# A change to a kernel

A Trainium2 kernel in raw Bass. Each change is traced through the code before it is run; then its result is given, and at the end why.

## The inputs

From the reference program:

~~~python
kernel_name = 'mk_vit_tower_d1_tok_img1024_r4_7b8331'
~~~

The reference program's inputs, by name, type and shape:

~~~text
x: float32 [8, 512, 256, 4]
L0_tok_weight: float32 [256, 4]
L0_tok_weighted_sum: float32 [256, 256]
L0_attn_qkv_w: float32 [768, 256]
L0_attn_qkv_b: float32 [768]
L0_attn_out_w: float32 [256, 256]
L0_attn_out_b: float32 [256]
L0_ffn_Wg: float32 [256, 8]
L0_ffn_bg: float32 [8]
L0_ffn_W1: float32 [8, 256, 1024]
L0_ffn_b1: float32 [8, 1024]
L0_ffn_W2: float32 [8, 1024, 256]
L0_ffn_b2: float32 [8, 256]
~~~

## The kernel

This version passes the check below. Parts that the changes do not touch are left out, as marked.

~~~python
from contextlib import ExitStack
import concourse.bass as bass
from concourse import mybir
F32 = mybir.dt.float32
F32R = mybir.dt.float32r
F16 = mybir.dt.float16
I32 = mybir.dt.int32
ALU = mybir.AluOpType
ACT = mybir.ActivationFunctionType
AX = mybir.AxisListType
P = 128
BATCHES = 8
TOKENS = 512
TT = TOKENS // P
D = 256
DK = D // P
TAPS = 4
XK = D * TAPS // P
HEADS = 16
HD = D // HEADS
GROUPS = HEADS // 4
QKV = 3 * D
EXPERTS = 8
HIDDEN = 1024
HM = HIDDEN // P
CHUNKS = EXPERTS * HM
LAG = 3
HBUFS = 4
UNITS = GROUPS * TT
LN_EPS = 1e-5
NORM_EPS = 1e-12
SCORE_SCALE = HD ** -0.5
ONE_BITS = 127 << 23
EXPONENT = 0x7F800000
RSQRT_GUESS = 0x5F3759DF
TOP = 2.0 ** 14
FLOOR = 2.0 ** -40
def attention_order(alone=False):
    steps = []
    for t in range(TT):
        steps += [(MIX[t - 1] - 0.05 if t else 0.3, "split", t), (MIX[t], "mix", t),
                  (9.0 + 1.5 * t, "ln1_turn", t), (10.55 + 1.5 * t, "qkv", t), (10.6 + 1.5 * t, "rotate", t),
                  (UNIT[max(t - 1, 0)] + 0.1 * min(t, 1), "unit", t), (UNIT[t] + 0.3, "stack", t)]
    steps += [(6.8, "ln1", 0), (15.7, "qk_norm", 0), (24.0, "out_bias", 0)]
    if alone:
        early = ["mix_weights 0", "split_half 0", "mix_weights 1", "split_half 1", "split 1", "split 2", "mix 0",
                 "split 3", "mix 1", "projections 0", "ln1_half 0", "mix 2", "mix 3", "ln1_turn 0", "ln1_turn 1",
                 "ln1_half 1", "qkv 0", "rotate 0", "ln1_turn 2", "qkv 1", "rotate 1", "ln1_turn 3", "qkv 2",
                 "rotate 2", "qkv 3", "rotate 3", "qk_norm 0", "unit 0", "unit 1", "stack 0", "unit 2", "stack 1",
                 "unit 3", "stack 2", "stack 3", "projections 1", "out_bias 0"]
        steps = [(0.1 * k, name.split()[0], int(name.split()[1])) for k, name in enumerate(early)]
    first = 25.6
    for n in range(2 * UNITS):
        steps.append((first + PACE * n, "scores", n))
    for u in range(UNITS):
        steps.append((first + PACE * min(2 * u + 3, 2 * UNITS) + 1e-6, "weigh", u))
    for g in range(GROUPS):
        steps += [(first + PACE * (8 * (g + 1) + 1) + 0.15, "out_copy", g),
                  (first + PACE * (8 * (g + 1) + 3) + 0.2, "out_turn", g)]
    tail = first + PACE * (2 * UNITS + 4) + 1
    for t in range(TT):
        steps += [(tail + t, "att_turn", t), (tail + t + 1.1, "project", t), (tail + 7.6 + 0.8 * t, "ln2_turn", t),
                  (tail + 8.5 + 0.8 * t, "logits", t)]
    steps += [(tail + 5.2, "ln2", 0), (tail + 11.2, "gates", 0), (tail + 12.7, "gates_turn", 0),
              (tail + 13.7, "bias2", 0)]
    steps.sort(key=lambda s: s[0])
    return steps
PACE = 0.66
MIX = [2.1, 3.5, 4.9, 6.3]
UNIT = [19.1, 20.0, 20.9, 21.8]
PIECES = 4
def bodies():
    attention = attention_order()
    prep = [(0.4 + 0.9 * p, "parts", PIECES + p) for p in range(PIECES)]
    for e in range(2, EXPERTS):
        start = HM * (e - 1)
        early = (-4.0, -2.3, 0.9, 2.3, 3.1, 3.9, 4.7)
        late = (0.2, 1.2, 3.6, 4.3, 5.0, 5.8, 6.6)
        stages = [("maxima", 2 * e), ("maxima", 2 * e + 1), ("scales", e)]
        stages += [("parts", PIECES * e + p) for p in range(PIECES)]
        prep += [(start + at, *stage) for at, stage in zip(early if e == 2 else late, stages)]
    def merge(waiting, done=0):
        waiting, order = sorted(waiting, key=lambda s: s[0]), []
        for c in range(CHUNKS + LAG):
            if c < CHUNKS:
                if c >= done:
                    order.append(("f1", c))
                while waiting and waiting[0][0] < c + 0.5:
                    order.append(waiting.pop(0)[1:])
            else:
                while waiting:
                    order.append(waiting.pop(0)[1:])
            if c >= LAG:
                order.append(("f2", c - LAG))
                if (c - LAG) % HM == HM - 1:
                    order.append(("acc", (c - LAG) // HM))
            while waiting and waiting[0][0] < c + 1:
                order.append(waiting.pop(0)[1:])
        return order
    between = {("scores", 3): [("maxima", 0), ("maxima", 1), ("reduce", 0), ("scales", 0)],
               ("scores", 7): [("parts", 0)], ("scores", 11): [("parts", 1)],
               ("scores", 15): [("parts", 2)], ("scores", 19): [("parts", 3)],
               ("scores", 31): [("maxima", 2), ("maxima", 3), ("reduce", 1), ("scales", 1)],
               ("logits", TT - 1): [("f1", 0)],
               ("gates", 0): [("f1", 1)]}
    first = []
    for step in attention_order(alone=True):
        first += [step[1:]] + between.get(step[1:], [])
    return first, merge(attention + prep, done=2), merge(attention), merge([])
def exps_first(order):
    order = list(order)
    for k in range(len(order) - 1):
        if order[k][0] == "f1" and order[k + 1][0] == "scores":
            order[k], order[k + 1] = order[k + 1], order[k]
    return order
class Signal:
    def __init__(self, sem, per_batch):
        self.sem, self.per_batch = sem, per_batch
    def at(self, batch, count):
        return batch * self.per_batch + count
def wait(eng, signal, batch, count):
    value = signal.at(batch, count)
    if not (isinstance(value, int) and value <= 0):
        eng.wait_ge(signal.sem, value)
class Chain:
    def __init__(self, sem):
        self.sem, self.count = sem, 0
    def link(self, eng, ins):
        ins.then_inc(self.sem, 1)
        self.count += 1
        eng.wait_ge(self.sem, self.count)
def build(nc, x_t, mix_w, mix_sum_t, qkv_w_t, qkv_b, out_w_t, out_b, gate_w, gate_b, w1, b1_t, w2, b2,
          rope_cos, rope_sin, unit, out):
    first_order, second_order, merged, last_order = bodies()
    w1_parts = nc.dram_tensor("w1_parts", [EXPERTS, P, 2, DK, HIDDEN], F16, kind="Internal").ap()
    maxima_rows = nc.dram_tensor("maxima_rows", [EXPERTS - 2, P, 3], F32, kind="Internal").ap()
    w2_parts = nc.dram_tensor("w2_parts", [EXPERTS, P, 2, HM, D], F16, kind="Internal").ap()
    with ExitStack() as ctx:
        def sb(name, shape, dt=F32):
            return ctx.enter_context(nc.sbuf_tensor(name, shape, dt))
        def bank(name):
            return ctx.enter_context(nc.psum_tensor(name, [P, 512], F32))
        def two_banks(name):
            return ctx.enter_context(nc.psum_tensor(name, [P, 2, 512], F32))
        def sem(name):
            return ctx.enter_context(nc.semaphore(name))
        def signal(name, per_batch):
            return Signal(sem(name), per_batch)
        ident = sb("ident", [P, P])
        mix = sb("mix", [P, 2, XK, D], F32R)
        qkvw = sb("qkvw", [P, 2, DK, QKV], F32R)
        outw = sb("outw", [P, 2, DK, D], F32R)
        qkvb = sb("qkvb", [P, QKV])
        outb = sb("outb", [P, D])
        gatew = sb("gatew", [P, DK, EXPERTS])
# ... lines 156 to 163 left out
        unscale = sb("unscale", [P, EXPERTS])
        raw = sb("raw", [P, 4096])
        w1s = [sb(f"w1s{i}", [P, 2, DK, HIDDEN], F16) for i in range(2)]
        w2s = [sb(f"w2s{i}", [P, 2, HM, D], F16) for i in range(2)]
        xraw = [sb(f"xraw{i}", [P, XK, P]) for i in range(2)]
        resid = sb("resid", [P, TT, D])
# ... lines 170 to 174 left out
        tmp_b = sb("tmp_b", [P, 2 * D])
        stack = sb("stack", [P, 2, HEADS, 4, HD], F16)
        qt = sb("qt", [P, HEADS // 2, TOKENS], F16)
        kt = sb("kt", [P, HEADS // 2, TOKENS], F16)
# ... lines 179 to 185 left out
        units_at = probs[1]
        stacks = [stack, probs[1][:, 2:4, :].rearrange("p j t -> p (j t)").bitcast(F16)
                  .rearrange("p (a h s d) -> p a h s d", a=2, h=HEADS, s=4)]
        squares = [probs[0][:, t, :] for t in range(TT)]
# ... lines 190 to 237 left out
        set_hi = sem("set_hi")
        set_lo = sem("set_lo")
        raw_in = [sem(f"raw_in{i}") for i in range(2)]
        maxima = sem("maxima")
        maxima_all = sem("maxima_all")
        maxima_out = sem("maxima_out")
        maxima_in = sem("maxima_in")
        scales = sem("scales")
        scale_v = Chain(sem("scale_v"))
        parts_hi = sem("parts_hi")
# ... lines 248 to 303 left out
        def x_rows(b, t):
            return spare_w1[:, t - 2] if b == 0 and t >= 2 else xraw[t % 2]
        def x_parts(b, t, half):
            return odd_x[half] if b == 0 and t % 2 else (xh[:, half_x[half]], xl[:, half_x[half]])
        def x_landed(eng, b, t):
            if b == 0 and t >= 2:
                eng.wait_ge(x_first[t - 2], 16)
            else:
                wait(eng, x_in[t % 2], b, 16 * (t // 2 + 1) - (16 if b else 0))
        def x_free(eng, b, t, half):
            back = 2 if b == 0 else 1
            if t >= back or b:
                wait(eng, x_used, b, 2 * (t - back) + half + 1)
        def score_banks(n, alone):
            return both_h if alone and n % 2 else both_s
        def qkv_banks(t, alone):
            return bank_h if alone and t % 2 else bank_s
        def stack_slots(t, a):
            stack_t = stacks[t % 2]
            high, low = ((stack_t[:, 0, :, 0:4:2, :], stack_t[:, 0, :, 1:4:2, :]) if a == 0 else
                         (stack_t[:, 1, :, 0:2, :], stack_t[:, 1, :, 2:4, :]))
            values = units_at[:, t % 2, a * D:(a + 1) * D].rearrange("p (h d) -> p h d", d=HD)
            return high, low, values.unsqueeze(2).broadcast_to([P, HEADS, 2, HD])
        def piece(p, part):
            half, quarter = divmod(p % PIECES, PIECES // 2)
            w = (w2s if half else w1s)[p // PIECES % 2]
            cut = slice(1024 * quarter, 1024 * (quarter + 1))
            return (w[:, part].rearrange("p k n -> p (k n)")[:, cut],
                    raw[:, 2048 * half:2048 * (half + 1)][:, cut], scl[:, half:half + 1])
        def run(eng, steps):
            def ordered(steps_):
                return exps_first(steps_) if eng is nc.scalar else steps_
            for stage, n in first_order:
                steps(stage, n, 0 if stage == "f1" else None, 0)
            for stage, n in ordered(second_order):
                steps(stage, n, 0, 1)
            for i in range(1, BATCHES - 1):
                for stage, n in ordered(merged):
                    steps(stage, n, i, i + 1)
            for stage, n in last_order:
                steps(stage, n, BATCHES - 1, None)
        taps = raw[:, 0:TAPS * D].rearrange("p (t o) -> p t o", t=TAPS)
        sums = raw[:, TAPS * D:(TAPS + DK) * D].rearrange("p (k o) -> p k o", k=DK)
        raw_qkv = raw[:, 2048:2048 + DK * QKV]
        raw_out = raw[:, 2048 + DK * QKV:2048 + DK * (QKV + D)]
        made = probs[0][:].rearrange("p j t -> p (j t)")
        half_x = [slice(XK // 2 * i, XK // 2 * (i + 1)) for i in range(2)]
        half_mix = [slice(XK // 2 * D * i, XK // 2 * D * (i + 1)) for i in range(2)]
        flat_mix = [mix[:, part].rearrange("p k o -> p (k o)") for part in range(2)]
        def make_mix(eng, half):
            rows = made.rearrange("p (k o) -> p k o", o=D)
            eng.wait_ge(mix_in[0], 32)
            if half:
                eng.wait_ge(mix_in[1], 16)
            for k in range(XK)[half_x[half]]:
                ins = eng.tensor_tensor(rows[:, k, :], sums[:, k % DK, :], taps[:, k // DK, :], ALU.mult)
            ins.then_inc(mix_made[half], 1)
        @block.sync
        def _(sp):
            def load_x(b, tiles):
                for t in tiles:
                    if b:
                        wait(sp, x_lo, b, 2 * (t - 1))
                        wait(sp, x_hi, b, 2 * (t - 1))
                    sp.dma_start(x_rows(b, t)[:], x_t[b * TT + t])\
                        .then_inc(x_first[t - 2] if b == 0 and t >= 2 else x_in[t % 2].sem, 16)
            sp.dma_start(sums, mix_sum_t.rearrange("(k p) o -> p k o", p=P)).then_inc(mix_in[0], 16)
            sp.dma_start(taps[:, 0:TAPS // 2], mix_w[0:TAPS // 2].partition_broadcast(P)).then_inc(mix_in[0], 16)
            load_x(0, [0])
            sp.dma_start(taps[:, TAPS // 2:TAPS], mix_w[TAPS // 2:TAPS].partition_broadcast(P))\
              .then_inc(mix_in[1], 16)
            load_x(0, [1, 2, 3])
            sp.dma_start(raw_qkv.rearrange("p (k n) -> p k n", k=DK),
                         qkv_w_t.rearrange("(k p) n -> p k n", p=P)).then_inc(proj_in[0], 16)
            sp.dma_start(raw_out.rearrange("p (k n) -> p k n", k=DK),
                         out_w_t.rearrange("(k p) n -> p k n", p=P)).then_inc(proj_in[1], 16)
            for dst, src in ((ident, unit), (qkvb, qkv_b.partition_broadcast(P)), (cos, rope_cos), (sin, rope_sin),
                             (outb, out_b.partition_broadcast(P)), (gatew, gate_w.rearrange("(k p) e -> p k e", p=P)),
                             (gateb, gate_b.partition_broadcast(P)), (b1raw, b1_t)):
                sp.dma_start(dst[:], src).then_inc(consts_in, 16)
            for part in range(3):
                sp.dma_start(b2raw[part * EXPERTS:(part + 1) * EXPERTS], b2).then_inc(b2_in, 16)
            def load_raw_w1(e):
                if e:
                    sp.wait_ge(parts_lo, PIECES * (e - 1) + PIECES // 2)
                else:
                    sp.wait_ge(set_lo, 2)
                sp.dma_start(raw[:, 0:2048].rearrange("p (k n) -> p k n", k=DK),
                             w1[e].rearrange("(k p) n -> p k n", p=P)).then_inc(raw_in[0], 16)
            def load_raw_w2(e):
                if e:
                    sp.wait_ge(parts_lo, PIECES * e)
                else:
                    sp.wait_ge(set_lo, 4)
                sp.dma_start(raw[:, 2048:4096].rearrange("p (k n) -> p k n", k=HM),
                             w2[e].rearrange("(k p) n -> p k n", p=P)).then_inc(raw_in[1], 16)
            def share_maxima(e):
                sp.wait_ge(maxima, 3 * (e + 1))
                sp.dma_start(maxima_rows[e - 2], mx[:]).then_inc(maxima_out, 16)
                sp.wait_ge(maxima_out, 16 * (e - 1))
                sp.wait_ge(scales, e)
                wait(sp, b2_done, 1, 0)
                sp.dma_start(mxs, maxima_rows[e - 2].partition_broadcast(P)).then_inc(maxima_in, 16)
            def load_raw(e):
                load_raw_w1(e)
                load_raw_w2(e)
            def store_parts(e):
                sp.wait_ge(parts_hi, PIECES * (e + 1))
                sp.wait_ge(parts_lo, PIECES * (e + 1))
                sp.dma_start(w1_parts[e], w1s[e % 2][:]).then_inc(parts_out[e % 2], 16)
                sp.dma_start(w2_parts[e], w2s[e % 2][:]).then_inc(parts_out[e % 2], 16)
            def load_expert(b, e):
                s = e % 2
                wait(sp, z_ready, b, HM * (e - 1))
                sp.dma_start(w1s[s][:], w1_parts[e]).then_inc(w1_in[s].sem, 16)
                wait(sp, f2_done, b, HM * (e - 1))
                sp.dma_start(w2s[s][:], w2_parts[e]).then_inc(w2_in[s].sem, 16)
            def turn_stacks(b, tiles):
                for t in tiles:
                    for a in range(2):
                        wait(sp, stack_ready, b, 2 * t + a + 1)
                        if t == 0:
                            wait(sp, scored, b, 0)
                        else:
                            wait(sp, stack_turned[a], b, 16 * t)
                        sp.dma_start_transpose((qt, kt)[a][:, :, t * P:(t + 1) * P],
                                               stacks[t % 2][:, a].rearrange("p h s d -> p (h s d)"))\
                          .then_inc(stack_turned[a].sem, 16)
            def store(b):
                for half in range(2):
                    tiles = slice(TT // 2 * half, TT // 2 * (half + 1))
                    wait(sp, acc_done, b, EXPERTS * TT - TT // 2 * (1 - half))
                    sp.dma_start(out[b].rearrange("(t p) d -> p t d", p=P)[:, tiles], accs[b % 2][:, tiles])\
                      .then_inc(stored.sem, 16)
            load_raw_w1(0)
            load_x(1, [0, 1])
            turn_stacks(0, range(TT))
            load_raw_w2(0)
            load_raw(1)
            store_parts(0)
            load_x(1, [2, 3])
            load_raw(2)
            store_parts(1)
            share_maxima(2)
            for e in range(2, EXPERTS):
                if e == 3:
                    turn_stacks(1, range(TT))
                if e + 1 < EXPERTS:
                    load_raw(e + 1)
                store_parts(e)
                if e + 1 < EXPERTS:
                    share_maxima(e + 1)
            for done in parts_out:
                sp.wait_ge(done, 32 * EXPERTS // 2)
            load_x(2, [0, 1])
            load_expert(1, 0)
            load_expert(1, 1)
            store(0)
            def body(b, more, far):
                if more:
                    load_x(b + 1, [2, 3])
                for e in range(2, EXPERTS):
                    load_expert(b, e)
                    if more and e == 3:
                        turn_stacks(b + 1, range(TT))
                if far:
                    load_x(b + 2, [0, 1])
                if more:
                    load_expert(b + 1, 0)
                    load_expert(b + 1, 1)
                store(b)
            for i in range(1, BATCHES - 2):
                body(i, True, True)
            body(BATCHES - 2, True, False)
# ... lines 478 to 480 left out
        def _(pool):
            def steps(stage, n, fb, ab):
                if stage == "f1":
                    wait(pool, h_hi, fb, 2 * (n + 1))
                    wait(pool, f2_done, fb, n - HBUFS + 1)
                    pool.tensor_tensor(hl[n % HBUFS][:], h32[n % 2][:], hh[n % HBUFS][:], ALU.subtract)\
                        .then_inc(h_lo.sem, 1)
                elif stage == "rotate":
                    wait(pool, qkv_out, ab, 2 * n + 1)
                    wait(pool, summed, ab, n)
                    wait(pool, b2_done, ab, 0)
                    pool.tensor_tensor(tmp_a[:].rearrange("p (h d) -> p h d", d=HD),
                                       qk[:, n, :].rearrange("p (h d) -> p h d", d=HD),
                                       cos[:, n, :].unsqueeze(1).broadcast_to([P, 2 * HEADS, HD]), ALU.mult)\
                        .then_inc(cosined.sem, 1)
                elif stage == "reduce":
                    pool.wait_ge(maxima, 3 * (n + 1))
                    if n:
                        pool.wait_ge(scales, n)
                    pool.partition_all_reduce(mxr[:], mx[:], P, bass.bass_isa.ReduceOp.max).then_inc(maxima_all, 1)
                elif stage == "out_bias":
                    wait(pool, ln1_out, ab, TT)
                    if fb is None:
                        wait(pool, scored, ab, 2)
                    pool.tensor_tensor(resid[:], resid[:], outb[:].unsqueeze(1).broadcast_to([P, TT, D]),
                                       ALU.add).then_inc(resid_biased.sem, 1)
            pool.memset(v1[:, :, :, 1, :], 1.0).then_inc(pool_consts, 1)
            pool.wait_ge(consts_in, 16 * 8)
            run(pool, steps)
        @block.scalar
        def _(act):
            def copy(out_ap, in_ap):
                return act.activation(out_ap, in_ap, ACT.Copy)
            def split_x(b, t, halves):
                x_landed(act, b, t)
                for half in halves:
                    x_free(act, b, t, half)
                    copy(x_parts(b, t, half)[0], x_rows(b, t)[:, half_x[half]]).then_inc(x_hi.sem, 1)
            def steps(stage, n, fb, ab):
# ... lines 520 to 523 left out
                elif stage == "mix_weights":
                    act.wait_ge(mix_made[n], 1)
                    copy(flat_mix[0][:, half_mix[n]], made[:, half_mix[n]]).then_inc(set_hi, 1)
                elif stage == "projections":
                    w, cut = ((qkvw, raw_qkv), (outw, raw_out))[n]
                    act.wait_ge(proj_in[n], 16)
                    copy(w[:, 0].rearrange("p k n -> p (k n)"), cut).then_inc(set_hi, 1)
# ... lines 531 to 536 left out
                elif stage == "rotate":
                    wait(act, qkv_out, ab, 2 * n + 1)
                    wait(act, weighed, ab, 0)
                    act.activation(squares[n], qk[:, n, :], ACT.Square).then_inc(squared.sem, 1)
                elif stage == "stack":
                    wait(act, qk_unit, ab, n + 1)
                    for a in range(2):
# ... lines 544 to 547 left out
                        copy(high, unit_qk).then_inc(stack_hi.sem, 1)
                elif stage == "scores":
                    u, half = divmod(n, 2)
                    if half == 0:
# ... lines 552 to 563 left out
                    wait(act, qkv_done, ab, TT)
                    copy(turned_h[:, n % 2], tile_ps[n % 2]).then_inc(att_hi.sem, 1)
                elif stage == "ln2_turn":
                    wait(act, ln2_turned, ab, n + 1)
                    if n >= 2:
                        wait(act, gated, ab, n - 1)
                        wait(act, ln2_lo, ab, n - 1)
                    copy(wide[:, n % 2], tile_ps[n % 2]).then_inc(ln2_wide.sem, 1)
                    wait(act, z_ready, ab - 1, 0)
                    copy(x16s[ab % 2][:, 0, :, n * P:(n + 1) * P], tile_ps[n % 2]).then_inc(ln2_wide.sem, 1)
                elif stage == "gates":
                    wait(act, logit, ab, 1)
                    act.activation(eg[:], lg[:], ACT.Exp, scale=-1.0).then_inc(gexp.sem, 1)
                elif stage == "gates_turn":
                    wait(act, gturned, ab, 1)
                    wait(act, b2_done, ab, 0)
                    copy(wt, bank_m[0:3 * EXPERTS, :]).then_inc(gt_out.sem, 1)
                elif stage == "f1":
                    e, m = divmod(n, HM)
                    wait(act, z_ready, fb, n + 1)
                    wait(act, h_lo, fb, n - 1)
                    act.activation(h32[n % 2][:], bank_h[n % 2][:, :], ACT.Relu,
                                   bias=b1s[:, e, m:m + 1]).then_inc(h_hi.sem, 1)
                    wait(act, f2_done, fb, n - HBUFS + 1)
                    act.activation(hh[n % HBUFS][:], bank_h[n % 2][:, :], ACT.Relu,
                                   bias=b1s[:, e, m:m + 1]).then_inc(h_hi.sem, 1)
                elif stage == "parts" and n >= PIECES:
                    e, p = divmod(n, PIECES)
                    act.wait_ge(scales, e + 1)
                    if e >= 2 and p == 0:
                        act.wait_ge(parts_out[e % 2], 32 * (e // 2))
                        wait(act, z_ready, 0, HM * (e - 1))
                    if e >= 2 and p == PIECES // 2:
                        wait(act, f2_done, 0, HM * (e - 1))
                    high, cut, scale = piece(n, 0)
                    act.activation(high, cut, ACT.Copy, scale=scale).then_inc(parts_hi, 1)
            run(act, steps)
        @block.tensor
        def _(pe):
            def parts(out_ap, high, low, w, lo_w, start=True, stop=True):
                n = len(high)
                for k in range(n):
                    pe.matmul(out_ap, high[k], w[k], start=start and k == 0, stop=False, skip_group_check=True)
                    pe.matmul(out_ap, high[k], lo_w[k], start=False, stop=False, skip_group_check=True)
                    last = pe.matmul(out_ap, low[k], w[k], start=False, stop=stop and k == n - 1,
                                     skip_group_check=True)
                return last
            def turn(signal_, t, source):
                for k in range(DK):
                    last = pe.transpose(tile_ps[t % 2][:, k, :], source(k), ident[:])
                last.then_inc(signal_.sem, 1)
            def steps(stage, n, fb, ab):
                if stage == "mix":
                    wait(pe, mixed_out, ab, 2 * (n - 1))
                    if n < 2:
                        wait(pe, accn_ready, ab, 0)
                    for half in range(2):
                        if n == 0 and fb is None:
                            pe.wait_ge(set_lo, half + 1)
                        wait(pe, x_hi, ab, 2 * n + half + 1)
                        wait(pe, x_lo, ab, 2 * n + half + 1)
                        ks = range(XK)[half_x[half]]
                        high, low = x_parts(ab, n, half)
                        last = parts(bank_s[n % 2][:, 0:D], [high[:, k % (XK // 2), :] for k in ks], [low[:, k % (XK // 2), :] for k in ks],
                                     [mix[:, 0, k, :] for k in ks], [mix[:, 1, k, :] for k in ks],
                                     start=half == 0, stop=half == 1)
                        last.then_inc(x_used.sem, 1)
                elif stage == "ln1_turn":
# ... lines 632 to 634 left out
                    elif n == 1:
                        wait(pe, ln2_wide, ab, 0)
                    else:
                        wait(pe, gt_out, ab, 0)
                    if n == 0 and fb is None:
                        pe.wait_ge(consts_in, 16 * 8)
                    turn(ln1_turned, n, lambda k: normed[:, n, k * P:(k + 1) * P])
                elif stage == "qkv":
                    wait(pe, ln1_hi, ab, n + 1)
                    wait(pe, ln1_lo, ab, n + 1)
                    wait(pe, mixed_out, ab, 2 * TT)
                    if fb is None and n >= 2:
                        wait(pe, qkv_out, ab, 2 * (n - 1))
                    elif fb is not None:
                        wait(pe, qkv_out, ab, 2 * n)
                    at_qk, at_v = qkv_banks(n, fb is None)
                    if n == 0 and fb is None:
                        pe.wait_ge(set_lo, 3)
                    high = [turned_h[:, n % 2, k, :] for k in range(DK)]
                    low = [turned_l[:, n % 2, k, :] for k in range(DK)]
                    parts(at_qk[:, :], high, low, [qkvw[:, 0, k, 0:2 * D] for k in range(DK)],
                          [qkvw[:, 1, k, 0:2 * D] for k in range(DK)])
                    last = parts(at_v[:, 0:D], high, low, [qkvw[:, 0, k, 2 * D:QKV] for k in range(DK)],
                                 [qkvw[:, 1, k, 2 * D:QKV] for k in range(DK)])
                    last.then_inc(qkv_done.sem, 1)
                elif stage == "scores":
                    (g, tile), half = divmod(n // 2, TT), n % 2
                    if n == 0:
                        for turned in stack_turned:
                            wait(pe, turned, ab, 16 * TT)
                        wait(pe, qkv_out, ab, 2 * TT)
                    wait(pe, exped, ab, n - (1 if fb is None else 0))
                    for j in range(2):
                        h = 4 * g + 2 * half + j
# ... lines 669 to 702 left out
                elif stage == "project":
# ... lines 704 to 706 left out
                    wait(pe, h2_out, ab, n - 1)
                    if n == 0 and fb is None:
                        pe.wait_ge(set_lo, 4)
                    last = parts(bank_s[n % 2][:, 0:D], [turned_h[:, n % 2, k, :] for k in range(DK)],
                                 [turned_l[:, n % 2, k, :] for k in range(DK)], [outw[:, 0, k, :] for k in range(DK)],
                                 [outw[:, 1, k, :] for k in range(DK)])
# ... lines 713 to 742 left out
                elif stage == "f1":
                    e, m = divmod(n, HM)
                    if n == 0:
                        wait(pe, ln2_lo, fb, TT)
                    if m == 0 and fb == 0:
                        pe.wait_ge(parts_lo, PIECES * e + PIECES // 2)
                    elif m == 0:
                        wait(pe, w1_in[e % 2], fb - 1, 16 * (e // 2 + 1))
                    wait(pe, h_hi, fb, 2 * (n - 1))
                    w = w1s[e % 2]
                    for k in range(DK):
                        for wp, xp in ((0, 0), (0, 1), (1, 0)):
                            last = pe.matmul(bank_h[n % 2][:, :], w[:, wp, k, m * P:(m + 1) * P], x16s[fb % 2][:, xp, k, :],
                                             start=(k == 0 and wp + xp == 0), stop=(k == DK - 1 and wp == 1),
                                             skip_group_check=True)
                    last.then_inc(z_ready.sem, 1)
                elif stage == "f2":
                    e, m = divmod(n, HM)
                    wait(pe, h_lo, fb, n + 1)
                    if m == 0 and fb == 0:
                        pe.wait_ge(parts_lo, PIECES * (e + 1))
                    elif m == 0:
                        wait(pe, w2_in[e % 2], fb - 1, 16 * (e // 2 + 1))
                    w = w2s[e % 2]
                    for t in range(TT):
                        if m == 0 and t % 2 == 0:
                            wait(pe, acc_done, fb, TT * (e - 1) + t + 2)
                        o = bank_f[t // 2][:, t % 2 * D:(t % 2 + 1) * D]
                        high, low = hh[n % HBUFS][:, t * P:(t + 1) * P], hl[n % HBUFS][:, t * P:(t + 1) * P]
                        pe.matmul(o, high, w[:, 0, m, :], start=(m == 0 and t % 2 == 0), stop=False,
                                  skip_group_check=True)
                        pe.matmul(o, high, w[:, 1, m, :], start=False, stop=False, skip_group_check=True)
                        last = pe.matmul(o, low, w[:, 0, m, :], start=False, stop=(m == HM - 1),
                                         skip_group_check=True)
                        if m == HM - 1 and t == TT // 2 - 1:
                            last.then_inc(f2_half.sem, 1)
                    last.then_inc(f2_done.sem, 1)
            run(pe, steps)
        @block.vector
        def _(dve):
            def rsqrt(v, cut):
                a, b, c = y1[:, cut], y2[:, cut], y3[:, cut]
                att_v.link(dve, dve.tensor_scalar(b.bitcast(I32), v.bitcast(I32), 1, None,
                                                  ALU.logical_shift_right))
                att_v.link(dve, dve.tensor_scalar(a.bitcast(I32), b.bitcast(I32), -1.0, float(RSQRT_GUESS),
                                                  ALU.mult, ALU.add))
                for _ in range(3):
                    att_v.link(dve, dve.scalar_tensor_tensor(b, a, -0.5, a, ALU.mult, ALU.mult))
                    att_v.link(dve, dve.tensor_tensor(c, b, v, ALU.mult))
                    att_v.link(dve, dve.scalar_tensor_tensor(a, c, 1.5, a, ALU.add, ALU.mult))
            def norm_scale(tiles):
                st, g, m, v = stats[:, tiles], gap[:, tiles], mean[:, tiles], var[:, tiles]
                dve.tensor_tensor(g, st[:, :, 0, 1], st[:, :, 1, 1], ALU.subtract)
                dve.tensor_tensor(m, st[:, :, 0, 1], st[:, :, 1, 1], ALU.add)
                att_v.link(dve, dve.tensor_tensor(v, st[:, :, 0, 2], st[:, :, 1, 2], ALU.add))
                dve.tensor_scalar(m, m, 0.5, None, ALU.mult)
                dve.tensor_scalar(v, v, 1.0 / D, LN_EPS, ALU.mult, ALU.add)
                att_v.link(dve, dve.scalar_tensor_tensor(g, g, 0.25, g, ALU.mult, ALU.mult))
                att_v.link(dve, dve.tensor_tensor(v, v, g, ALU.add))
                rsqrt(v, tiles)
            def split_x(b, t, halves):
                x_landed(dve, b, t)
                for half in halves:
                    high, low = x_parts(b, t, half)
                    wait(dve, x_hi, b, 2 * t + half + 1)
                    x_free(dve, b, t, half)
                    dve.tensor_tensor(low, x_rows(b, t)[:, half_x[half]], high.bitcast(F32), ALU.subtract)\
                        .then_inc(x_lo.sem, 1)
            def steps(stage, n, fb, ab):
# ... lines 812 to 815 left out
                elif stage == "mix_weights":
# ... lines 817 to 821 left out
                    dve.tensor_tensor(flat_mix[1][:, half_mix[n]], made[:, half_mix[n]],
                                      flat_mix[0][:, half_mix[n]].bitcast(F32), ALU.subtract).then_inc(set_lo, 1)
                elif stage == "projections":
                    w, cut = ((qkvw, raw_qkv), (outw, raw_out))[n]
                    high, low = (w[:, part].rearrange("p k n -> p (k n)") for part in range(2))
                    dve.wait_ge(set_hi, 3 + n)
                    dve.tensor_tensor(low, cut, high.bitcast(F32), ALU.subtract).then_inc(set_lo, 1)
                elif stage == "mix":
                    wait(dve, x_used, ab, 2 * (n + 1))
# ... lines 831 to 846 left out
                elif stage == "ln1_turn":
                    if n == 0 and fb is None:
                        dve.wait_ge(consts_in, 16 * 8)
                    wait(dve, ln1_hi, ab, n + 1)
# ... lines 851 to 855 left out
                elif stage == "qkv":
# ... lines 857 to 861 left out
                    dve.tensor_tensor(v1[:, n, :, 0, :], at_v[:, 0:D].rearrange("p (h d) -> p h d", d=HD),
                                      qkvb[:, 2 * D:QKV].rearrange("p (h d) -> p h d", d=HD), ALU.add)\
                       .then_inc(qkv_out.sem, 1)
                elif stage == "rotate":
# ... lines 866 to 879 left out
                elif stage == "qk_norm":
# ... lines 881 to 883 left out
                    rsqrt(flat, slice(0, TT * 2 * HEADS))
                elif stage == "unit":
                    wait(dve, weighed, ab, 0)
                    if n >= 2:
# ... lines 888 to 890 left out
                    dve.tensor_tensor(units_at[:, n % 2, :].rearrange("p (h d) -> p h d", d=HD),
                                      qk[:, n, :].rearrange("p (h d) -> p h d", d=HD), scale, ALU.mult)\
                       .then_inc(qk_unit.sem, 1)
                elif stage == "stack":
                    wait(dve, qk_unit, ab, n + 1)
                    for a in range(2):
# ... lines 897 to 939 left out
                elif stage == "gates":
# ... lines 941 to 956 left out
                    if ab == 0:
                        dve.tensor_copy(gws[0][:], wg[:]).then_inc(accn_ready.sem, 1)
                    else:
                        dve.tensor_tensor(gws[ab % 2][:], wg[:], unscale[:].unsqueeze(1).broadcast_to([P, TT, EXPERTS]),
                                          ALU.mult).then_inc(accn_ready.sem, 1)
# ... lines 962 to 967 left out
                elif stage == "acc":
# ... lines 969 to 973 left out
                                                            ALU.mult))
                    for t in range(TT):
                        if t == 0:
                            wait(dve, f2_half, fb, n + 1)
                        elif t == TT // 2:
                            wait(dve, f2_done, fb, HM * (n + 1))
                        dve.scalar_tensor_tensor(acc[:, t, :], bank_f[t // 2][:, t % 2 * D:(t % 2 + 1) * D],
                                                 gw[:, t, n:n + 1], acc[:, t, :], ALU.mult, ALU.add)\
                           .then_inc(acc_done.sem, 1)
                elif stage == "maxima":
                    e, second = divmod(n, 2)
                    dve.wait_ge(raw_in[second], 16 * (e + 1))
                    if e > 2:
                        dve.wait_ge(maxima_out, 16 * (e - 2))
                    elif e:
                        dve.wait_ge(maxima_all, e)
                    if not second:
                        dve.tensor_reduce(mx[:, 2:3], b1raw[:, e, :], AX.X, ALU.max, apply_absolute_value=True)\
                           .then_inc(maxima, 1)
                    dve.tensor_reduce(mx[:, second:second + 1], raw[:, 2048 * second:2048 * (second + 1)], AX.X,
                                      ALU.max, apply_absolute_value=True).then_inc(maxima, 1)
                elif stage == "scales":
                    make_scales(n)
                elif stage == "parts":
                    high, _, _ = piece(n, 0)
                    low, cut, scale = piece(n, 1)
                    if n < PIECES:
                        dve.tensor_scalar(high, cut, scale, None, ALU.mult).then_inc(parts_hi, 1)
                    dve.wait_ge(parts_hi, n + 1)
                    dve.scalar_tensor_tensor(low, cut, scale, high, ALU.mult, ALU.subtract).then_inc(parts_lo, 1)
            def stack_b2():
                dve.wait_ge(b2_in, 16 * 3)
                dve.wait_ge(consts_in, 16 * 8)
                b2_made.link(dve, dve.tensor_copy(b2sb[:], b2raw[:]))
                dve.tensor_reduce(b2low[:], ident[0:3 * EXPERTS, 2 * EXPERTS:3 * EXPERTS], AX.X, ALU.add)
                b2_made.link(dve, dve.scalar_tensor_tensor(b2raw[:], b2sb[:].bitcast(F32), -2.0, b2raw[:],
                                                           ALU.mult, ALU.add))
                b2_made.link(dve, dve.scalar_tensor_tensor(b2sb[:], b2raw[:], b2low[:], b2sb[:].bitcast(F32),
                                                           ALU.mult, ALU.add))
            def make_scales(e):
                link = scale_v.link
                if e < 2:
                    dve.wait_ge(maxima_all, e + 1)
                else:
                    dve.wait_ge(maxima_in, 16 * (e - 1))
                    link(dve, dve.tensor_reduce(mxr[:], mxs.rearrange("p r c -> p c r"), AX.X, ALU.max))
                dve.scalar_tensor_tensor(bound[:, 0:1], mxr[:, 0:1], float(D), mxr[:, 2:3], ALU.mult, ALU.add)
                link(dve, dve.tensor_copy(bound[:, 1:2], mxr[:, 1:2]))
                link(dve, dve.tensor_scalar(bound[:], bound[:], FLOOR, None, ALU.max))
                link(dve, dve.tensor_scalar(pow2[:].bitcast(I32), bound[:].bitcast(I32), EXPONENT, None,
                                            ALU.bitwise_and))
                link(dve, dve.tensor_scalar(inv2[:].bitcast(I32), pow2[:].bitcast(I32), -1.0,
                                            float(2 * ONE_BITS), ALU.mult, ALU.add))
                if e:
                    dve.wait_ge(parts_hi, PIECES * e)
                link(dve, dve.tensor_scalar(scl[:], inv2[:], TOP, None, ALU.mult))
                link(dve, dve.scalar_tensor_tensor(unscale[:, e:e + 1], pow2[:, 0:1], TOP ** -2, pow2[:, 1:2],
                                                   ALU.mult, ALU.mult))
                dve.tensor_scalar(b1s[:, e, :], b1raw[:, e, :], scl[:, 0:1], None, ALU.mult).then_inc(scales, 1)
            run(dve, steps)
_OUTS = [((8, 512, 256), "float32")]
def _rope_tables(np):
    pos = np.arange(TOKENS, dtype=np.float32)
    half = HD // 2
    inv = (np.float32(1.0) / np.power(np.float32(2500), np.arange(half, dtype=np.float32) / np.float32(half)))
    theta = (pos[:, None] * inv.astype(np.float32)[None, :]).astype(np.float32)
    s, c = np.sin(theta), np.cos(theta)
    cos = np.repeat(c, 2, axis=1)
    sin = np.stack([-s, s], axis=-1).reshape(TOKENS, HD)
    return [np.ascontiguousarray(a.reshape(TT, P, HD).transpose(1, 0, 2)).astype(np.float32) for a in (cos, sin)]
def kernel(**inputs):
# ... lines 1045 to 1051 left out
    laid = {
# ... lines 1053 to 1066 left out
        "rope_sin": sin,
        "unit": _np.eye(P, dtype=_np.float32),
    }
    nc = _bacc.Bacc("TRN2", target_bir_lowering=False, num_devices=1)
    arrays, args = {}, []
    for name, a in laid.items():
        a = _np.ascontiguousarray(a)
        arrays[f"in_{name}_dram"] = a
        args.append(nc.dram_tensor(f"in_{name}_dram", a.shape, _mybir.dt.from_np(a.dtype), kind="ExternalInput").ap())
    for n, (shape, dtype) in enumerate(_OUTS):
        dt = _mybir.dt.from_np(_np.dtype(dtype))
        args.append(nc.dram_tensor(f"out_{n}_dram", shape, dt, kind="ExternalOutput").ap())
# ... lines 1079 to 1083 left out
~~~

## The check

Each version is built for the chip and then run in the instruction-level simulator with its race detector on. The run must end, and the outputs must be finite and agree with the reference within bounds. A version can fail by a data race, a semaphore race, a deadlock, NaN or inf, wrong values, a read of memory that it has not written, or a refusal by the build. The simulator fills memory that was never written with NaN and refuses most reads of bytes that still belong to an earlier tile. The race detector takes semaphore waits and drains, with what follows from them, as order. Queue order serves between TensorE's matmuls and transposes, except in the row-tile case below; on another engine it does not order a compute instruction's write after an earlier compute instruction's read, whatever the distance. It also counts as data races, when nothing orders them, two engines on one PSUM bank and 32-partition quadrant, reads included; two matmuls from different row tiles of one tiling mode into one bank and quadrant; and two Pool instructions in which different Q7 cores both read or both write the same 16 partitions, the cores being counted from each operand's start partition. A wait on an engine's compute instruction covers its earlier compute instructions. Most reads of SBUF or PSUM bytes last written under another tensor's name are refused, padding included.

## Change 1, to the kernel above

~~~diff
--- before.py
+++ after.py
@@ -47,8 +47,9 @@
                  "split 3", "mix 1", "projections 0", "ln1_half 0", "mix 2", "mix 3", "ln1_turn 0", "ln1_turn 1",
                  "ln1_half 1", "qkv 0", "rotate 0", "ln1_turn 2", "qkv 1", "rotate 1", "ln1_turn 3", "qkv 2",
                  "rotate 2", "qkv 3", "rotate 3", "qk_norm 0", "unit 0", "unit 1", "stack 0", "unit 2", "stack 1",
-                 "unit 3", "stack 2", "stack 3", "projections 1", "out_bias 0"]
+                 "unit 3", "stack 2", "stack 3", "projections 1"]
         steps = [(0.1 * k, name.split()[0], int(name.split()[1])) for k, name in enumerate(early)]
+        steps.append((30.0, "out_bias", 0))
     first = 25.6
     for n in range(2 * UNITS):
         steps.append((first + PACE * n, "scores", n))
@@ -71,12 +72,12 @@
 PIECES = 4
 def bodies():
     attention = attention_order()
-    prep = [(0.4 + 0.9 * p, "parts", PIECES + p) for p in range(PIECES)]
+    prep = []
     for e in range(2, EXPERTS):
         start = HM * (e - 1)
-        early = (-4.0, -2.3, 0.9, 2.3, 3.1, 3.9, 4.7)
+        early = (-7.7, -4.0, 2.3, 3.1, 3.9, 4.7)
         late = (0.2, 1.2, 3.6, 4.3, 5.0, 5.8, 6.6)
-        stages = [("maxima", 2 * e), ("maxima", 2 * e + 1), ("scales", e)]
+        stages = [("maxima", 2 * e), ("maxima", 2 * e + 1)][e == 2:] + [("scales", e)]
         stages += [("parts", PIECES * e + p) for p in range(PIECES)]
         prep += [(start + at, *stage) for at, stage in zip(early if e == 2 else late, stages)]
     def merge(waiting, done=0):
@@ -97,10 +98,10 @@
             while waiting and waiting[0][0] < c + 1:
                 order.append(waiting.pop(0)[1:])
         return order
-    between = {("scores", 3): [("maxima", 0), ("maxima", 1), ("reduce", 0), ("scales", 0)],
-               ("scores", 7): [("parts", 0)], ("scores", 11): [("parts", 1)],
-               ("scores", 15): [("parts", 2)], ("scores", 19): [("parts", 3)],
-               ("scores", 31): [("maxima", 2), ("maxima", 3), ("reduce", 1), ("scales", 1)],
+    between = {("scores", 0): [("maxima", 0), ("maxima", 1), ("reduce", 0), ("scales", 0),
+                               ("parts", 0), ("parts", 1), ("parts", 2), ("parts", 3)],
+               ("scores", 12): [("maxima", 2), ("maxima", 3), ("reduce", 1), ("scales", 1), ("parts", 4), ("parts", 5)],
+               ("scores", 20): [("parts", 6), ("parts", 7)], ("scores", 28): [("maxima", 4)],
                ("logits", TT - 1): [("f1", 0)],
                ("gates", 0): [("f1", 1)]}
     first = []
@@ -344,8 +345,9 @@
                 steps(stage, n, BATCHES - 1, None)
         taps = raw[:, 0:TAPS * D].rearrange("p (t o) -> p t o", t=TAPS)
         sums = raw[:, TAPS * D:(TAPS + DK) * D].rearrange("p (k o) -> p k o", k=DK)
-        raw_qkv = raw[:, 2048:2048 + DK * QKV]
-        raw_out = raw[:, 2048 + DK * QKV:2048 + DK * (QKV + D)]
+        spare_w2 = w2s[1][:].rearrange("p a k n -> p (a k n)").bitcast(F32)
+        raw_qkv = spare_w2[:, 0:DK * QKV]
+        raw_out = spare_w2[:, DK * QKV:DK * (QKV + D)]
         made = probs[0][:].rearrange("p j t -> p (j t)")
         half_x = [slice(XK // 2 * i, XK // 2 * (i + 1)) for i in range(2)]
         half_mix = [slice(XK // 2 * D * i, XK // 2 * D * (i + 1)) for i in range(2)]
@@ -393,8 +395,6 @@
             def load_raw_w2(e):
                 if e:
                     sp.wait_ge(parts_lo, PIECES * e)
-                else:
-                    sp.wait_ge(set_lo, 4)
                 sp.dma_start(raw[:, 2048:4096].rearrange("p (k n) -> p k n", k=HM),
                              w2[e].rearrange("(k p) n -> p k n", p=P)).then_inc(raw_in[1], 16)
             def share_maxima(e):
@@ -435,20 +435,23 @@
                     wait(sp, acc_done, b, EXPERTS * TT - TT // 2 * (1 - half))
                     sp.dma_start(out[b].rearrange("(t p) d -> p t d", p=P)[:, tiles], accs[b % 2][:, tiles])\
                       .then_inc(stored.sem, 16)
+            load_raw_w2(0)
             load_raw_w1(0)
             load_x(1, [0, 1])
             turn_stacks(0, range(TT))
-            load_raw_w2(0)
             load_raw(1)
             store_parts(0)
-            load_x(1, [2, 3])
             load_raw(2)
             store_parts(1)
+            load_x(1, [2, 3])
             share_maxima(2)
             for e in range(2, EXPERTS):
                 if e == 3:
-                    turn_stacks(1, range(TT))
-                if e + 1 < EXPERTS:
+                    turn_stacks(1, [0, 1])
+                    load_raw_w1(e + 1)
+                    turn_stacks(1, [2, 3])
+                    load_raw_w2(e + 1)
+                elif e + 1 < EXPERTS:
                     load_raw(e + 1)
                 store_parts(e)
                 if e + 1 < EXPERTS:
@@ -587,7 +590,7 @@
                     wait(act, f2_done, fb, n - HBUFS + 1)
                     act.activation(hh[n % HBUFS][:], bank_h[n % 2][:, :], ACT.Relu,
                                    bias=b1s[:, e, m:m + 1]).then_inc(h_hi.sem, 1)
-                elif stage == "parts" and n >= PIECES:
+                elif stage == "parts" and n >= 2 * PIECES:
                     e, p = divmod(n, PIECES)
                     act.wait_ge(scales, e + 1)
                     if e >= 2 and p == 0:
@@ -997,7 +1000,7 @@
                 elif stage == "parts":
                     high, _, _ = piece(n, 0)
                     low, cut, scale = piece(n, 1)
-                    if n < PIECES:
+                    if n < 2 * PIECES:
                         dve.tensor_scalar(high, cut, scale, None, ALU.mult).then_inc(parts_hi, 1)
                     dve.wait_ge(parts_hi, n + 1)
                     dve.scalar_tensor_tensor(low, cut, scale, high, ALU.mult, ALU.subtract).then_inc(parts_lo, 1)
~~~

### Trace

1. The diff, hunk by hunk.
 - `attention_order(alone=True)`: `out_bias` moves to time 30.0 (Pool; `resid`, `resid_biased`).
 - `bodies`: `prep` loses parts 4..7. Expert 2 keeps maxima 5 and scales 2 at new times and parts 8..11 at their old ones.
 - `between`: expert 0 follows scores 0, expert 1 is spread after scores 12 and 20, and maxima 4 follows scores 28.
 - `raw_qkv`, `raw_out`: moved from `raw[2048:4096]` to a view of `w2s[1]`.
 - `load_raw_w2(0)`: loses its wait on `set_lo` 4.
 - SP: `load_raw_w2(0)` comes first, `load_x(1,[2,3])` comes later, and `turn_stacks(1)` is split around `load_raw_w1(4)`.
 - The high halves of parts 4..7 move from ACT to DVE (`parts_hi`).

2. `out_bias`. Scores 6 has key 29.56 and scores 7 has 30.22, so it lies between them. Pool meets reduce 0 first, which waits `maxima` 3. `wait(pool, scored, ab, 2)` needs only early scores. Nothing printed that feeds the maxima or scores needs `resid_biased`. It ends before reduce 1, so Pool has no cycle here.

3. Expert 2 list. `[..][e == 2:]` drops maxima 4, leaving maxima 5, scales 2 and four parts: six stages for six times. With start 8 they fall at 0.3, 4.0, 10.3, 11.1, 11.9 and 12.7. Maxima 4 gives two increments (7, 8) and maxima 5 gives the ninth, which is what `sp.wait_ge(maxima, 9)` asks.

4. Space and legality of the new view. `w2s[1]` holds 2*8*256 = 4096 fp16, which is 2048 fp32 per partition. `DK*QKV` = 1536 and `DK*(QKV+D)` = 2048, so the two views fill it exactly. The DMA writes and the ACT and DVE reads all go through the one tensor `w2s1`. The operands are SBUF fp32 at 4-byte-aligned starts.

5. Do the DVE writes of `w2s[1]` (parts 6, 7) overtake reads of `raw_qkv` or `raw_out`? ACT reads end in `set_hi` 3 and 4, and DVE waits `3 + n` before its own read. DVE's own read precedes the later write with links of `scale_v` between: make_scales(0) and (1) wait on later DVE instructions, which covers the earlier ones. PE reads only `qkvw` and `outw`. Ordered.

6. Is another early tenant in `w2s[1]`? Batch 0 uses `spare_w1` and `odd_x`, whose definitions are left out. `x_rows` puts tiles 2 and 3 in `spare_w1`, 2*1024 fp32, the size of one `w1s`. No printed line puts `odd_x` in `w2s[1]`; the seat is undecided by the page and remains a residual risk, since the projection loads wait on nothing.

7. `load_raw_w2(0)` without its wait writes `raw[:, 2048:4096]`. `taps` ends at 1024 and `sums` at 1536. The old readers of the upper half are now in `w2s[1]`, so the wait guarded nothing that remains. `load_raw_w1(0)` still waits `set_lo` 2 for the lower half.

8. First-order chain by hand. Maxima 0 and 1 wait `raw_in` 16 and 16. Reduce 0 waits `maxima` 3. Scales 0 waits `maxima_all` 1. Parts 0..3 bring `parts_hi` and `parts_lo` to 4. SP then issues `load_raw_w1(1)` at `parts_lo` 2 and w2 at 4, and `store_parts(0)` at 4. After scores 12, maxima 2 and 3 wait `raw_in` 32 and `maxima_all` 1; reduce 1 waits `maxima` 6 and `scales` 1. Parts 4 and 5 give 6, opening `load_raw_w1(2)`; parts 6 and 7 give 8, opening `load_raw_w2(2)` and `store_parts(1)`. Maxima 4 after scores 28 waits `raw_in[0]` 48, already opened by part 5. No wait looks forward.

9. Are `w1s[1]` bytes safe when DVE now writes them in the first order? If `spare_w1` lies there, ACT reads are covered by `x_hi`, which DVE waited in each split, and DVE's own by the chain. PE reads of x parts are covered by DVE's `x_used` wait of 8 at mix 3. PE reads expert 1 only after `parts_lo` 6 or 8.

10. Can different increments meet one wait on `parts_hi`? DVE makes 1..8 and ACT makes 9 on. ACT part 8 waits `scales` 3, which DVE gives after part 7 and after `parts_hi` 8. The two producers are ordered. Part 7's read of `scl` comes before the links of make_scales(2), so overwriting `scl` is ordered as well.

11. Second order, start. Maxima 5 waits `raw_in[1]` 48, issued before `load_x(1,[2,3])`. That load waits `x_lo` 8+2 and 8+4, that is, splits 0 and 1 of batch 1 at 0.3 and 2.05. Split 1 needs `x_used` 9 and 10 from mix 0 on PE, which needs only split 0 and earlier results. Then `share_maxima(2)` runs, and DVE reaches scales 2 at 4.0, after split 1. Split 2 at 3.45 needs tile 2, which SP loaded once split 0 was done. No cycle.

12. `mxs` is now written earlier, from after maxima 5 at 0.3 until scales 2 at 4.0; before it was from 5.7 to 8.9. Its seat is left out. The stages inside the new window are splits, mixes, f1 and f2. The old window held mix 3 at 6.3, ln1 at 6.8 and f1 and f2 as well, so mixes, f1 and f2 already ran beside it; the splits are new there. Batch 0's end is covered by `b2_done` and by DVE's maxima increment. Pool's rotate 0 at 10.6 needs `qkv_out`, made by DVE after scales 2.

13. Split transposes at e = 3. `load_raw_w1(4)` waits `parts_lo` 14, that is, part 13 at 21.0. Stack 2 is at 21.2 and stack 3 at 22.1; they need the turns of tiles 0 and 1, issued before that load. Part 13 needs scales 3 at 19.6 and `maxima_in` 32, issued in the e = 2 trip. `load_raw_w2(4)` waits `parts_lo` 16 from 22.6, after both stacks. Units 2 and 3 have partly unseen waits, but the printed data flow makes them need only stacks 0 and 1. Last trips (e = 4..7) keep the old form.

14. Weighing. No race, semaphore fault or cycle follows from the printed lines. The riskiest new access is the projection load into `w2s[1]`, later overwritten by parts 6 and 7; `dve.wait_ge(set_hi, 3 + n)` with the `scale_v` links closes it. Only the unseen seat of `odd_x` leaves doubt, as a possible data race. A pass is expected.

Verdict before the run: it passes the check (chance of passing: 80 in 100).

### Result

The version passed the check.

## Why change 1 passed

A near version deadlocked:

~~~text
DeadlockException: Deadlock detected!
simulate(): machine quiescent with 13 timeline(s) still parked — deadlock:
  Core 0: DVE waits for SP, SP waits for DVE.
  Core 0: DVE is stuck at I-21478 (EventSemaphore, just before kernel.py:994): raw_in0 (Sem112) is 32 and must be >= 48. SP I-118 (DMACopy, kernel.py:393) would add 16, but comes 4 instructions after I-112, where SP is stuck; 5 more instructions would add to it.
  Core 0: SP is stuck at I-112 (EventSemaphore, just before kernel.py:370): x_lo (Sem133) is 8 and must be >= 10. DVE I-21596 (TensorTensor, kernel.py:812) would add 1, but comes 68 instructions after I-21478, where DVE is stuck; 55 more instructions would add to it.
[cut]
~~~

From that version to this one:

~~~diff
--- before.py
+++ after.py
@@ -442,7 +442,7 @@
             load_raw(1)
             store_parts(0)
-            load_x(1, [2, 3])
             load_raw(2)
             store_parts(1)
+            load_x(1, [2, 3])
             share_maxima(2)
             for e in range(2, EXPERTS):
~~~

The easiest place to break was the SP queue after `store_parts(0)`. This change pulls maxima 4 into batch 0's own order, after scores 28. There DVE waits `raw_in[0]` for 48, the third w1 load, which `load_raw(2)` issues.

In the passing version that load stands ahead of `load_x(1, [2, 3])`. It waits only for `parts_lo` 6, which part 5 gives right after scores 12, so 48 can arrive.

The near version put `load_x(1, [2, 3])` first. Its tile 2 waits `wait(sp, x_lo, b, 2 * (t - 1))`, and the message shows this as `x_lo` 8, needing 10. The missing increments come from batch 1's split 0, in the second order. DVE is stuck at I-21478 with `raw_in0` 32, needing 48, and the w1 load that would give it (I-118) lies behind SP's stop at I-112. Each queue waits for something behind the other's stop.

Before the change, maxima 4 stood at 4.0 in the second order, after split 0 (0.3) and split 1 (2.05), so the old place of `load_x(1, [2, 3])` was safe.

The rule comes from the code and the message: each engine's queue stops at an unmet wait, so no later instruction on it can supply the increment.

The trace in hindsight. The forecast was right. Steps 8 and 11 decide it. Step 8 finds `raw_in[0]` 48 "already opened by part 5"; step 11 recounts the `x_lo` waits as 8+2 and 8+4, names splits 0 and 1 of batch 1, in the second order, as what meets them, and notes that `load_raw_w2(2)` is issued before that load. Together these close the cycle of the near version, although step 14 ranked the `w2s[1]` reuse as riskier. 

Steps 6, 9 and 12 rested partly on left-out definitions (`odd_x`, `spare_w1`, `mxs`), and step 13 on unseen waits of units 2 and 3. The pass settles, for this checker, that none of these gives a race or a deadlock; the chip was not run.

To carry over. When a consumer stage is moved into an earlier batch's order, check that the DMA feeding it is not queued behind another DMA whose wait needs work that the consumer's engine does only after that stage.
